# A change to a kernel

A Trainium2 kernel in Tile. Each change is traced through the code before it is run; then its result is given, and at the end why.

## The reference

~~~python
import numpy as np
import jax
import jax.numpy as jnp
def _softmax(x, axis=-1):
    return jax.nn.softmax(x, axis=axis)
def _gelu(x):
    return jax.nn.gelu(x, approximate=True)
def _silu(x):
    return jax.nn.silu(x)
def _sigmoid(x):
    return jax.nn.sigmoid(x)
def _layernorm(x, axis=-1, eps=1e-05):
    m = jnp.mean(x, axis=axis, keepdims=True)
    v = jnp.var(x, axis=axis, keepdims=True)
    return (x - m) / jnp.sqrt(v + eps)
def _scatter_add(tgt, idx, src, axis=0):
    return tgt.at[idx].add(src)
def _segment_sum(src, seg, n):
    return jax.ops.segment_sum(src, seg, n)
kernel_name = 'mk_gnn_resnorm_d1_gnn_r16_c835c6'
def setup_inputs(seed: int=0):
    np.random.seed(seed)
    _w = jnp.asarray
    def _rec_inputs():
        import jax
        import jax.numpy as jnp
        _gk = jax.random.key(seed)
        x = -0.0006008 + 1.001 * jax.random.normal(jax.random.fold_in(_gk, 1), (6250, 256), jnp.float32)
        src = jax.random.randint(jax.random.fold_in(_gk, 2), (100000,), 0, 6250, jnp.int32)
        dst = jnp.minimum((6250 * jax.random.uniform(jax.random.fold_in(_gk, 3), (100000,)) ** 2.0).astype(jnp.int32), 99999)
        _o = jnp.argsort(dst, stable=True)
        src = src[_o]
        dst = dst[_o]
        edge_attr_32 = 0.000398968 + 1.00027 * jax.random.normal(jax.random.fold_in(_gk, 11), (100000, 32), jnp.float32)
        edge_type_3 = jax.random.randint(jax.random.fold_in(_gk, 13), (100000,), 0, 3, jnp.int32)
        return (x, src, dst, edge_attr_32, edge_type_3)
    x, src, dst, edge_attr_32, edge_type_3 = _rec_inputs()
    def _L0_gnn_setup():
        import jax, jax.numpy as jnp
        import numpy as np
        N_NODES = 625
        N_EDGES = 10000
        D = 256
        NUM_REL = 3
        NUM_DISTS = 32
        N_LAYERS = 3
        def _gcn_forward(x, edge_index, edge_type, edge_attr, weights, roots, biases, edge_w, edge_b):
            n = x.shape[0]
            src, dst = (edge_index[0], edge_index[1])
            ew = edge_attr @ edge_w + edge_b
            rel_masks = [(edge_type == i).astype(x.dtype) for i in range(NUM_REL)]
            inv_cnt = [1.0 / jnp.maximum(jax.ops.segment_sum(m, dst, num_segments=n), 1.0) for m in rel_masks]
            for l in range(N_LAYERS):
                residual = x
                msg = jax.nn.relu(x[src] * ew)
                out = jnp.zeros((n, D), dtype=x.dtype)
                for i in range(NUM_REL):
                    h = jax.ops.segment_sum(msg * rel_masks[i][:, None], dst, num_segments=n)
                    h = h * inv_cnt[i][:, None]
                    out = out + h @ weights[l, i]
                out = out + x @ roots[l] + biases[l]
                x = residual + jax.nn.relu(out)
            return x
        key = jax.random.key(seed)
        ks = jax.random.split(key, 12)
        s = 1.0 / np.sqrt(D)
        inp = {'x': jax.random.normal(ks[0], (N_NODES, D), dtype=jnp.float32), 'edge_index': jax.random.randint(ks[1], (2, N_EDGES), 0, N_NODES, dtype=jnp.int32), 'edge_type': jax.random.randint(ks[2], (N_EDGES,), 0, NUM_REL, dtype=jnp.int32), 'edge_attr': jax.random.normal(ks[3], (N_EDGES, NUM_DISTS), dtype=jnp.float32), 'weights': jax.random.normal(ks[4], (N_LAYERS, NUM_REL, D, D), dtype=jnp.float32) * s, 'roots': jax.random.normal(ks[5], (N_LAYERS, D, D), dtype=jnp.float32) * s, 'biases': jax.random.normal(ks[6], (N_LAYERS, D), dtype=jnp.float32) * 0.01, 'edge_w': jax.random.normal(ks[7], (NUM_DISTS, D), dtype=jnp.float32) * (1.0 / np.sqrt(NUM_DISTS)), 'edge_b': jax.random.normal(ks[8], (D,), dtype=jnp.float32) * 0.01}
        return inp
    _L0_gnn_all = _L0_gnn_setup()
    _L0_gnn_in = {k: v for k, v in _L0_gnn_all.items() if k in ('weights', 'roots', 'biases', 'edge_w', 'edge_b')}
    del _L0_gnn_all
    return {'x': x, 'src': src, 'dst': dst, 'edge_attr_32': edge_attr_32, 'edge_type_3': edge_type_3, 'L0_gnn_weights': _L0_gnn_in['weights'], 'L0_gnn_roots': _L0_gnn_in['roots'], 'L0_gnn_biases': _L0_gnn_in['biases'], 'L0_gnn_edge_w': _L0_gnn_in['edge_w'], 'L0_gnn_edge_b': _L0_gnn_in['edge_b']}
def reference(x, src, dst, edge_attr_32, edge_type_3, L0_gnn_weights, L0_gnn_roots, L0_gnn_biases, L0_gnn_edge_w, L0_gnn_edge_b):
    import jax
    import jax.numpy as jnp
    def _L0_gnn_ref(x, edge_index, edge_type, edge_attr, weights, roots, biases, edge_w, edge_b):
        import jax, jax.numpy as jnp
        import numpy as np
        N_NODES = 625
        N_EDGES = 10000
        D = 256
        NUM_REL = 3
        NUM_DISTS = 32
        N_LAYERS = 3
        def _gcn_forward(x, edge_index, edge_type, edge_attr, weights, roots, biases, edge_w, edge_b):
            n = x.shape[0]
            src, dst = (edge_index[0], edge_index[1])
            ew = edge_attr @ edge_w + edge_b
            rel_masks = [(edge_type == i).astype(x.dtype) for i in range(NUM_REL)]
            inv_cnt = [1.0 / jnp.maximum(jax.ops.segment_sum(m, dst, num_segments=n), 1.0) for m in rel_masks]
            for l in range(N_LAYERS):
                residual = x
                msg = jax.nn.relu(x[src] * ew)
                out = jnp.zeros((n, D), dtype=x.dtype)
                for i in range(NUM_REL):
                    h = jax.ops.segment_sum(msg * rel_masks[i][:, None], dst, num_segments=n)
                    h = h * inv_cnt[i][:, None]
                    out = out + h @ weights[l, i]
                out = out + x @ roots[l] + biases[l]
                x = residual + jax.nn.relu(out)
            return x
        return _gcn_forward(x, edge_index, edge_type, edge_attr, weights, roots, biases, edge_w, edge_b)
    edge_index = jnp.stack([src, dst])
    x = _layernorm(x + _L0_gnn_ref(x, edge_index, edge_type_3, edge_attr_32, L0_gnn_weights, L0_gnn_roots, L0_gnn_biases, L0_gnn_edge_w, L0_gnn_edge_b), axis=-1)
    return x
_drawn_inputs = setup_inputs
def setup_inputs(seed=0):
    import zlib
    import numpy as np
    out = dict(_drawn_inputs(seed))
    spreads = {}
    factors = {'L0_gnn_biases': 8.0, 'L0_gnn_edge_b': 8.0}
    for name, (base, spread) in spreads.items():
        noise = np.random.default_rng([zlib.crc32(name.encode()), seed]).standard_normal(out[name].shape)
        drawn = base * np.exp(spread * noise) if base else spread * noise
        out[name] = jnp.asarray(drawn.astype(out[name].dtype))
    for name, factor in factors.items():
        out[name] = (out[name] * factor).astype(out[name].dtype)
    return out
~~~

## The kernel

This version passes the check below.

~~~python
from contextlib import ExitStack
import concourse.bass as bass
import concourse.tile as tile
from concourse import mybir
from concourse.masks import make_identity
from concourse._compat import with_exitstack
F32 = mybir.dt.float32
BF = mybir.dt.bfloat16
I32 = mybir.dt.int32
AF = mybir.ActivationFunctionType
ALU = mybir.AluOpType
AX = mybir.AxisListType
PSUM = bass.MemoryType.PSUM
DRAM = bass.MemoryType.DRAM
EPS = 1e-5
def split_edges(n_edges):
    for p in range(128, 0, -1):
        if n_edges % p == 0:
            return p, n_edges // p
@with_exitstack
def kernel_body(
    ctx: ExitStack,
    tc: tile.TileContext,
    x: bass.AP,
    src: bass.AP,
    dst: bass.AP,
    edge_attr: bass.AP,
    edge_type: bass.AP,
    weights: bass.AP,
    roots: bass.AP,
    biases: bass.AP,
    edge_w: bass.AP,
    edge_b: bass.AP,
    out: bass.AP,
):
    nc = tc.nc
    P = 128
    N, D = x.shape
    E, A = edge_attr.shape
    L, R = weights.shape[:2]
    NT = (N + P - 1) // P
    NP = NT * P
    K = R * NP
    HI = K // P
    NLAST = N - (NT - 1) * P
    EP, ET = split_edges(E)
    S = P - 1
    T = 4 * ((E // S + 1 + 3) // 4)
    ROWS = T * S + 1
    A1 = A + 1
    W = A + 3
    PAD = float(K + 1)
    DC = D // P
    NB = (R + 1) * DC
    const = ctx.enter_context(tc.tile_pool(name="const", bufs=1))
    dram = ctx.enter_context(tc.tile_pool(name="dram", bufs=1, space=DRAM))
    table = dram.tile([ROWS, W], F32, name="table")
    attr_t = dram.tile([A1, T * P], F32, name="attr_t")
    sums = dram.tile([K, D], F32, name="sums")
    x_mid = [dram.tile([N, D], F32, name=f"x_mid{l}") for l in range(L - 1)]
    def unordered(ins, group, reason):
        tc.declare_no_dep(ins.ins, group=group, reason=reason)
        tc.add_to_no_dep_group(group, ins.ins)
    def after_all(ins, earlier):
        for e in earlier:
            tc.add_manual_dep(ins.ins, e.ins.name, mybir.DependencyInfo(
                mybir.DependencyClass.Sync, mybir.DependencyReason.DATA))
    ident = const.tile([P, P], F32, name="ident")
    make_identity(nc, ident)
    ident_b = const.tile([P, P], BF, name="ident_b")
    nc.vector.tensor_copy(ident_b, ident)
    iota_f = const.tile([P, P], F32, name="iota_f")
    nc.gpsimd.iota(iota_f, pattern=[[1, P]], base=0, channel_multiplier=0,
                   allow_small_or_imprecise_dtypes=True)
    rel = const.tile([P, P], F32, name="rel")
    nc.gpsimd.iota(rel, pattern=[[1, P]], base=0, channel_multiplier=-1,
                   allow_small_or_imprecise_dtypes=True)
    row_f = const.tile([P, 1], F32, name="row_f")
    nc.gpsimd.iota(row_f, pattern=[[1, 1]], base=0, channel_multiplier=1,
                   allow_small_or_imprecise_dtypes=True)
    before = const.tile([P, P], F32, name="before")
    nc.vector.tensor_scalar(before, rel, 0.0, None, op0=ALU.is_gt)
    after = const.tile([P, P], F32, name="after")
    nc.vector.tensor_scalar(after, rel, 0.0, None, op0=ALU.is_lt)
    shift = const.tile([P, P], F32, name="shift")
    nc.vector.tensor_scalar(shift, rel, 1.0, None, op0=ALU.is_equal)
    ones = const.tile([P, P], F32, name="ones")
    nc.vector.memset(ones, 1.0)
    b_sb = const.tile([1, L, D], F32, name="b_sb")
    nc.scalar.dma_start(b_sb, biases[None, :, :])
    ew_sb = const.tile([A1, D], F32, name="ew_sb")
    nc.scalar.dma_start(ew_sb[:A, :], edge_w)
    nc.scalar.dma_start(ew_sb[A:A1, :], edge_b[None, :])
    x0 = const.tile([P, NT, D], F32, name="x0")
    nc.vector.memset(x0[:, NT - 1, :], 0.0)
    if NT > 1:
        nc.scalar.dma_start(x0[:, :NT - 1, :],
                            x[:(NT - 1) * P, :].rearrange("(c p) d -> p c d", p=P))
    nc.scalar.dma_start(x0[:NLAST, NT - 1, :], x[(NT - 1) * P:, :])
    inv = const.tile([P, HI], F32, name="inv")
    src_i = const.tile([P, T], I32, name="src_i")
    seg = const.tile([P, T], F32, name="seg")
    row_i = const.tile([P, T], I32, name="row_i")
    GA = 8
    with tc.tile_pool(name="keys", bufs=1) as keys, tc.tile_pool(name="hot", bufs=3) as hot, \
            tc.tile_pool(name="hist", bufs=1, space=PSUM) as hist_p:
        zero = keys.tile([P, 2048], F32, name="zero")
        nc.gpsimd.memset(zero, 0.0)
        zeroed = []
        flat = sums.rearrange("(p a) d -> p (a d)", p=P)
        width = K * D // P
        for c0 in range(0, width, 2048):
            c1 = min(width, c0 + 2048)
            zeroed.append(nc.sync.dma_start(flat[:, c0:c1], zero[:, :c1 - c0]))
        pad = keys.tile([P, W], F32, name="pad")
        nc.vector.memset(pad, 0.0)
        nc.vector.memset(pad[:, A1:A1 + 1], PAD)
        nc.sync.dma_start(table[0:1, :], pad[:1, :])
        for r0 in range(E + 1, ROWS, P):
            r1 = min(ROWS, r0 + P)
            nc.sync.dma_start(table[r0:r1, :], pad[:r1 - r0, :])
        dst_i = keys.tile([EP, ET], I32, name="dst_i")
        nc.sync.dma_start(dst_i, dst.rearrange("(p t) -> p t", p=EP))
        typ_i = keys.tile([EP, ET], I32, name="typ_i")
        nc.sync.dma_start(typ_i, edge_type.rearrange("(p t) -> p t", p=EP))
        src_e = keys.tile([EP, ET], I32, name="src_e")
        nc.sync.dma_start(src_e, src.rearrange("(p t) -> p t", p=EP))
        lo_i = keys.tile([EP, ET], I32, name="lo_i")
        nc.vector.tensor_scalar(lo_i, dst_i, P - 1, None, op0=ALU.bitwise_and)
        hi_i = keys.tile([EP, ET], I32, name="hi_i")
        nc.vector.tensor_scalar(hi_i, dst_i, 7, None, op0=ALU.arith_shift_right)
        lo = keys.tile([EP, ET], BF, name="lo")
        nc.vector.tensor_copy(lo, lo_i)
        hi = keys.tile([EP, ET], BF, name="hi")
        nc.vector.scalar_tensor_tensor(hi, typ_i, float(NT), hi_i, op0=ALU.mult, op1=ALU.add)
        meta = keys.tile([EP, ET, 3], F32, name="meta")
        nc.vector.memset(meta[:, :, 0], 1.0)
        key = keys.tile([EP, ET], F32, name="key")
        nc.vector.scalar_tensor_tensor(key, typ_i, float(NP), dst_i, op0=ALU.mult, op1=ALU.add)
        nc.vector.tensor_scalar(meta[:, :, 1], key, 1.0, None, op0=ALU.add)
        nc.vector.tensor_copy(meta[:, :, 2], src_e)
        iota_b = keys.tile([P, HI if HI > P else P], BF, name="iota_b")
        nc.gpsimd.iota(iota_b, pattern=[[1, iota_b.shape[1]]], base=0, channel_multiplier=0,
                       allow_small_or_imprecise_dtypes=True)
        before_b = keys.tile([P, P], BF, name="before_b")
        nc.vector.tensor_copy(before_b, before)
        def one_hots(t0, g):
            oh_lo = hot.tile([EP, GA, P], BF, name="oh_lo")
            nc.vector.tensor_tensor(oh_lo[:, :g], iota_b[:EP, None, :P].to_broadcast([EP, g, P]),
                                    lo[:, t0:t0 + g, None].to_broadcast([EP, g, P]), op=ALU.is_equal)
            oh_hi = hot.tile([EP, GA, HI], BF, name="oh_hi")
            nc.vector.tensor_tensor(oh_hi[:, :g], iota_b[:EP, None, :HI].to_broadcast([EP, g, HI]),
                                    hi[:, t0:t0 + g, None].to_broadcast([EP, g, HI]), op=ALU.is_equal)
            return oh_lo, oh_hi
        count_p = hist_p.tile([P, HI], F32, name="count_p")
        for t0 in range(0, ET, GA):
            g = min(GA, ET - t0)
            oh_lo, oh_hi = one_hots(t0, g)
            for i in range(g):
                nc.tensor.matmul(count_p, oh_lo[:, i, :], oh_hi[:, i, :],
                                 start=(t0 + i == 0), stop=(t0 + i == ET - 1))
        count = keys.tile([P, HI], F32, name="count")
        nc.vector.tensor_copy(count, count_p)
        least1 = keys.tile([P, HI], F32, name="least1")
        nc.vector.tensor_scalar(least1, count, 1.0, None, op0=ALU.max)
        nc.vector.reciprocal(inv, least1)
        run_a = keys.tile([P, HI], F32, name="run_a")
        run_b = keys.tile([P, HI], F32, name="run_b")
        nc.vector.memset(run_a[:, 0:1], 0.0)
        nc.vector.tensor_copy(run_a[:, 1:], count[:, :HI - 1])
        cur, nxt, step = run_a, run_b, 1
        while step < HI:
            nc.vector.tensor_copy(nxt[:, :step], cur[:, :step])
            nc.vector.tensor_add(nxt[:, step:], cur[:, step:], cur[:, :HI - step])
            cur, nxt, step = nxt, cur, 2 * step
        first_p = hist_p.tile([P, HI], F32, name="first_p")
        nc.tensor.matmul(first_p, before, count, start=True, stop=False)
        nc.tensor.matmul(first_p, ones, cur, start=False, stop=True)
        first = keys.tile([P, HI], F32, name="first")
        nc.vector.tensor_copy(first, first_p)
        used_p = hist_p.tile([P, HI], F32, name="used_p")
        nc.tensor.matmul(used_p, ident, first, start=True, stop=False, skip_group_check=True)
        place = keys.tile([EP, ET], F32, name="place")
        puts = []
        place_i = keys.tile([EP, ET], I32, name="place_i")
        with tc.tile_pool(name="rank", bufs=3) as rank, \
                tc.tile_pool(name="rank_p", bufs=2, space=PSUM) as rank_p:
            for t0 in range(0, ET, GA):
                g = min(GA, ET - t0)
                rec = rank.tile([EP, GA, W], F32, name="rec", bufs=4)
                nc.sync.dma_start(rec[:, :g, :A],
                                  edge_attr.rearrange("(p t) a -> p t a", p=EP)[:, t0:t0 + g, :])
                nc.scalar.activation(rec[:, :g, A:], meta[:, t0:t0 + g, :], AF.Copy)
                oh_lo, oh_hi = one_hots(t0, g)
                for h0 in range(0, g, 4):
                    h = min(4, g - h0)
                    row_p = rank_p.tile([P, 4, P], F32, name="row_p")
                    for i in range(h):
                        c = t0 + h0 + i
                        nc.tensor.matmul(row_p[:, i, :EP], lo[:, c:c + 1].to_broadcast([EP, P]),
                                         ident_b[:EP, :EP], start=True, stop=True)
                    lo_t = rank.tile([P, 4, P], F32, name="lo_t")
                    nc.vector.tensor_scalar(lo_t[:, :h, :EP], row_p[:, :h, :EP], row_f, None,
                                            op0=ALU.is_equal)
                    same = rank.tile([EP, 4, P], BF, name="same")
                    nc.vector.tensor_tensor(
                        same[:, :h, :EP], row_p[:EP, :h, :EP],
                        lo[:, t0 + h0:t0 + h0 + h, None].to_broadcast([EP, h, EP]), op=ALU.is_equal)
                    nc.vector.tensor_mul(same[:, :h, :EP], same[:, :h, :EP],
                                         before_b[:EP, None, :EP].to_broadcast([EP, h, EP]))
                    for i0 in range(0, h, 2):
                        n = min(2, h - i0)
                        at_p = rank_p.tile([EP, 2, HI], F32, name="at_p")
                        for i in range(i0, i0 + n):
                            used = rank.tile([P, HI], F32, name="used", bufs=4)
                            nc.scalar.activation(used, used_p, AF.Copy)
                            j = h0 + i
                            nc.tensor.matmul(used_p, oh_lo[:, j, :], oh_hi[:, j, :], start=False,
                                             stop=(t0 + j == ET - 1), skip_group_check=True)
                            nc.tensor.matmul(at_p[:, i - i0, :], lo_t[:, i, :EP], used,
                                             start=True, stop=False)
                            nc.tensor.matmul(at_p[:, i - i0, :], same[:, i, :EP], oh_hi[:, j, :],
                                             start=False, stop=True)
                        mine = rank.tile([EP, 2, HI], F32, name="mine")
                        j = h0 + i0
                        nc.vector.tensor_mul(mine[:, :n], at_p[:, :n], oh_hi[:, j:j + n, :])
                        nc.vector.tensor_reduce(place[:, t0 + j:t0 + j + n], mine[:, :n], AX.X, ALU.add)
                nc.vector.tensor_scalar(place_i[:, t0:t0 + g], place[:, t0:t0 + g], 1.0, None, op0=ALU.add)
                for i in range(g):
                    put = nc.gpsimd.indirect_dma_start(
                        out=table[:, :],
                        out_offset=bass.IndirectOffsetOnAxis(ap=place_i[:, t0 + i:t0 + i + 1], axis=0),
                        in_=rec[:, i, :], in_offset=None)
                    unordered(put, "table", "each edge has a row of its own")
                    puts.append(put)
    with tc.tile_pool(name="prep1", bufs=1) as prep1, tc.tile_pool(name="prep", bufs=3) as prep, \
            tc.tile_pool(name="prep_p", bufs=2, space=PSUM) as prep_p:
        key1 = prep1.tile([P, T], F32, name="key1")
        for t0 in range(0, T, GA):
            g = min(GA, T - t0)
            rec = prep.tile([P, GA, W], F32, name="rec_s")
            got = nc.sync.dma_start(rec[:, :g, :], bass.AP(
                tensor=table.tensor, offset=table.offset + t0 * S * W, ap=[[W, P], [S * W, g], [1, W]]))
            after_all(got, puts)
            nc.vector.tensor_copy(key1[:, t0:t0 + g], rec[:, :g, A1])
            nc.vector.tensor_copy(src_i[:, t0:t0 + g], rec[:, :g, A1 + 1])
            turned = prep.tile([A1, GA, P], F32, name="turned")
            for h0 in range(0, g, 4):
                h = min(4, g - h0)
                turn_p = prep_p.tile([A1, 4, P], F32, name="turn_p")
                for i in range(h):
                    nc.tensor.transpose(turn_p[:, i, :], rec[:, h0 + i, :A1], ident)
                nc.scalar.activation(turned[:, h0:h0 + h, :], turn_p[:, :h, :], AF.Copy)
            nc.scalar.dma_start(attr_t[:, t0 * P:(t0 + g) * P],
                                turned[:, :g, :].rearrange("a g p -> a (g p)"))
        begins = prep1.tile([P, T, 2], F32, name="begins")
        for c0 in range(0, T, 512):
            c1 = min(T, c0 + 512)
            prev_p = prep_p.tile([P, 512], F32, name="prev_p")
            nc.tensor.matmul(prev_p[:, :c1 - c0], shift, key1[:, c0:c1], start=True, stop=True)
            nc.vector.tensor_tensor(begins[:, c0:c1, 0], key1[:, c0:c1], prev_p[:, :c1 - c0],
                                    op=ALU.not_equal)
            seg_p = prep_p.tile([P, 512], F32, name="prev_p")
            nc.tensor.matmul(seg_p[:, :c1 - c0], after, begins[:, c0:c1, 0], start=True, stop=True)
            nc.vector.tensor_copy(seg[:, c0:c1], seg_p[:, :c1 - c0])
        nc.vector.tensor_mul(begins[:, :, 1], begins[:, :, 0], key1)
        nowhere = prep1.tile([P, 1], F32, name="nowhere")
        nc.vector.tensor_scalar(nowhere, row_f, PAD, None, op0=ALU.add)
        minus = prep1.tile([P, 1], F32, name="minus")
        nc.vector.tensor_scalar(minus, nowhere, 1.0, -1.0, op0=ALU.add, op1=ALU.mult)
        done = prep1.tile([P, 1], F32, name="done")
        nc.vector.tensor_scalar(done, row_f, 0.0, None, op0=ALU.is_gt)
        for c0 in range(0, T, 200):
            c1 = min(T, c0 + 200)
            to_p = prep_p.tile([P, 200, 2], F32, name="to_p")
            for t0 in range(c0, c1, 4):
                h = min(4, c1 - t0)
                oh = prep.tile([P, 4, P], F32, name="oh_seg")
                nc.vector.tensor_tensor(oh[:, :h], iota_f[:, None, :].to_broadcast([P, h, P]),
                                        seg[:, t0:t0 + h, None].to_broadcast([P, h, P]), op=ALU.is_equal)
                for i in range(h):
                    nc.tensor.matmul(to_p[:, t0 + i - c0, :], oh[:, i, :], begins[:, t0 + i, :],
                                     start=True, stop=True)
            to = prep.tile([P, 200, 2], F32, name="to")
            nc.vector.tensor_copy(to[:, :c1 - c0], to_p[:, :c1 - c0])
            row_s = prep.tile([P, 200], F32, name="row_s")
            nc.vector.scalar_tensor_tensor(row_s[:, :c1 - c0], to[:, :c1 - c0, 0], minus,
                                           to[:, :c1 - c0, 1], op0=ALU.mult, op1=ALU.add)
            nc.vector.tensor_scalar(row_i[:, c0:c1], row_s[:, :c1 - c0], done, nowhere,
                                    op0=ALU.mult, op1=ALU.add)
    state = ctx.enter_context(tc.tile_pool(name="state", bufs=1))
    x_sb = state.tile([P, NT, D], F32, name="x_sb")
    edge = ctx.enter_context(tc.tile_pool(name="edge", bufs=3))
    wpool = ctx.enter_context(tc.tile_pool(name="wpool", bufs=2))
    node = ctx.enter_context(tc.tile_pool(name="node", bufs=2))
    eps = const.tile([P, 1], F32, name="eps")
    nc.vector.memset(eps, EPS)
    def edge_phase(l, x_rows, readers):
        with tc.tile_pool(name=f"edge_p{l}", bufs=3, space=PSUM) as edge_p:
            last, puts = None, []
            for t0 in range(0, T, 2):
                if t0 % GA == 0:
                    g = min(GA, T - t0)
                    at = edge.tile([A1, GA, P], F32, name="at")
                    nc.sync.dma_start(at[:, :g, :].rearrange("a g p -> a (g p)"),
                                      attr_t[:, t0 * P:(t0 + g) * P])
                xs = edge.tile([P, 2, D], F32, name="xs", bufs=6)
                ew_p = edge_p.tile([P, 2, D], F32, name="ew_p")
                for i in range(2):
                    t = t0 + i
                    nc.gpsimd.indirect_dma_start(
                        out=xs[:, i, :], out_offset=None, in_=x_rows[:, :],
                        in_offset=bass.IndirectOffsetOnAxis(ap=src_i[:, t:t + 1], axis=0))
                    nc.tensor.matmul(ew_p[:, i, :], at[:, t % GA, :], ew_sb, start=True, stop=True)
                oh = edge.tile([P, 2, P], F32, name="oh")
                nc.vector.tensor_tensor(oh, iota_f[:, None, :].to_broadcast([P, 2, P]),
                                        seg[:, t0:t0 + 2, None].to_broadcast([P, 2, P]), op=ALU.is_equal)
                prod = edge.tile([P, 2, D], F32, name="prod")
                nc.vector.tensor_mul(prod, ew_p, xs)
                msg = edge.tile([P, 2, D], F32, name="msg")
                nc.scalar.activation(msg, prod, AF.Relu)
                sum_p = edge_p.tile([P, 2, D], F32, name="sum_p")
                for i in range(2):
                    if last is None:
                        nc.vector.memset(msg[0:1, 0, :], 0.0)
                    else:
                        nc.vector.tensor_copy(msg[0:1, i, :], last)
                    nc.tensor.matmul(sum_p[:, i, :], oh[:, i, :], msg[:, i, :], start=True, stop=True)
                    last = sum_p[0:1, i, :]
                res = edge.tile([P, 2, D], F32, name="res", bufs=4)
                nc.scalar.activation(res, sum_p, AF.Copy)
                for i in range(2):
                    put = nc.gpsimd.indirect_dma_start(
                        out=sums[:, :],
                        out_offset=bass.IndirectOffsetOnAxis(ap=row_i[:, t0 + i:t0 + i + 1], axis=0),
                        in_=res[:, i, :], in_offset=None, bounds_check=K - 1, oob_is_err=False)
                    unordered(put, f"sums{l}", "each segment has a row of its own")
                    after_all(put, readers)
                    puts.append(put)
        return puts
    def load_weights(l):
        w_sb = wpool.tile([P, NB, D], F32, name="w_sb")
        nc.scalar.dma_start(w_sb[:, :R * DC, :], weights[l].rearrange("r (c p) e -> p (r c) e", p=P))
        nc.scalar.dma_start(w_sb[:, R * DC:, :], roots[l].rearrange("(c p) e -> p c e", p=P))
        return w_sb
    def node_phase(l, w_sb, x_in, x_out, puts):
        loads = []
        rows = sums.rearrange("(r c p) d -> c p r d", r=R, p=P)
        with tc.tile_pool(name=f"node_p{l}", bufs=2, space=PSUM) as node_p:
            for c in range(NT):
                n = P if c < NT - 1 else NLAST
                h = node.tile([P, R, D], F32, name="h", bufs=3)
                loads.append(nc.sync.dma_start(h, rows[c]))
                after_all(loads[-1], puts)
                hs = node.tile([P, R, D], F32, name="hs")
                nc.vector.tensor_mul(hs, h, inv[:, c::NT, None].to_broadcast([P, R, D]))
                t_p = node_p.tile([P, NB, P], F32, name="t_p")
                for k in range(NB):
                    r, d = divmod(k, DC)
                    block = hs[:, r, d * P:(d + 1) * P] if r < R else x_in[:, c, d * P:(d + 1) * P]
                    nc.tensor.transpose(t_p[:, k, :], block, ident)
                t_s = node.tile([P, NB, P], F32, name="t_s")
                nc.scalar.activation(t_s[:, :NB // 2], t_p[:, :NB // 2], AF.Copy)
                nc.vector.tensor_copy(t_s[:, NB // 2:], t_p[:, NB // 2:])
                o_p = node_p.tile([P, D], F32, name="o_p")
                for k in range(NB):
                    nc.tensor.matmul(o_p, t_s[:, k, :], w_sb[:, k, :], start=(k == 0), stop=False)
                nc.tensor.matmul(o_p, ones[0:1, :], b_sb[:, l, :], start=False, stop=True)
                nc.vector.scalar_tensor_tensor(x_sb[:, c, :], o_p, 0.0, x_in[:, c, :],
                                               op0=ALU.max, op1=ALU.add)
                if x_out is not None:
                    nc.scalar.dma_start(x_out[c * P:c * P + n, :], x_sb[:n, c, :])
                    continue
                y = node.tile([P, D], F32, name="y")
                nc.vector.tensor_add(y, x_sb[:, c, :], x0[:, c, :])
                stats = node.tile([P, nc.vector.BN_STATS_DIM], F32, name="stats")
                nc.vector.bn_stats(stats, y)
                mv = node.tile([P, nc.vector.BN_AGGR_DIM], F32, name="mv")
                nc.vector.bn_aggr(mv, stats)
                std = node.tile([P, 1], F32, name="std")
                nc.scalar.activation(std, mv[:, 1:2], AF.Sqrt, bias=eps)
                rstd = node.tile([P, 1], F32, name="rstd")
                nc.vector.reciprocal(rstd, std)
                o_s = node.tile([P, D], F32, name="o_s", bufs=3)
                nc.vector.tensor_scalar(o_s, y, mv[:, 0:1], rstd, op0=ALU.subtract, op1=ALU.mult)
                nc.sync.dma_start(out[c * P:c * P + n, :], o_s[:n, :])
        return loads
    readers = zeroed
    for l in range(L):
        w_sb = load_weights(l)
        puts = edge_phase(l, x if l == 0 else x_mid[l - 1], readers)
        readers = node_phase(l, w_sb, x0 if l == 0 else x_sb, x_mid[l] if l < L - 1 else None, puts)
_INS = ['x', 'src', 'dst', 'edge_attr_32', 'edge_type_3', 'L0_gnn_weights', 'L0_gnn_roots',
        'L0_gnn_biases', 'L0_gnn_edge_w', 'L0_gnn_edge_b']
def kernel(**inputs):
    import numpy as _np
    import concourse.bacc as _bacc
    import concourse.tile as _tile
    from concourse import mybir as _mybir
    from concourse.bass_utils import run_bass_kernel_spmd as _run
    nc = _bacc.Bacc("TRN2", target_bir_lowering=False, num_devices=1)
    arrays, args = {}, []
    for name in _INS:
        a = _np.ascontiguousarray(inputs[name])
        arrays[f"in_{name}_dram"] = a
        args.append(nc.dram_tensor(f"in_{name}_dram", a.shape, _mybir.dt.from_np(a.dtype),
                                   kind="ExternalInput").ap())
    shape = tuple(inputs["x"].shape)
    args.append(nc.dram_tensor("out_0_dram", shape, _mybir.dt.float32, kind="ExternalOutput").ap())
    with _tile.TileContext(nc) as tc:
        kernel_body(tc, *args)
    r = _run(nc, [arrays], core_ids=[0])
    return r.results[0]["out_0_dram"]
~~~

## The check

Each version is built for the chip and then run in the instruction-level simulator with its race detector on. The run must end, and the outputs must be finite and agree with the reference within bounds. A version can fail by a data race, a semaphore race, a deadlock, NaN or inf, wrong values, a read of memory that it has not written, or a refusal by the build. The simulator fills memory that was never written with NaN and refuses most reads of bytes that still belong to an earlier tile. Tile gives a tile its slot at its first write; tiles of one tag take their slots in the order in which the code first writes them, while other ready work may be reordered; a deadlock over slots is found when the kernel is built. The race detector takes semaphore waits and drains, with what follows from them, as order. Queue order serves between TensorE's matmuls and transposes, except in the row-tile case below; on another engine it does not order a compute instruction's write after an earlier compute instruction's read, whatever the distance. It also counts as data races, when nothing orders them, two engines on one PSUM bank and 32-partition quadrant, reads included; two matmuls from different row tiles of one tiling mode into one bank and quadrant; and two Pool instructions in which different Q7 cores both read or both write the same 16 partitions, the cores being counted from each operand's start partition. A wait on an engine's compute instruction covers its earlier compute instructions. Most reads of SBUF or PSUM bytes last written under another tensor's name are refused, padding included.

## Change 1, to the kernel above

~~~diff
--- before.py
+++ after.py
@@ -18,7 +18,7 @@
         if n_edges % p == 0:
             return p, n_edges // p
 @with_exitstack
-def kernel_body(
+def general_path(
     ctx: ExitStack,
     tc: tile.TileContext,
     x: bass.AP,
@@ -291,7 +291,7 @@
     state = ctx.enter_context(tc.tile_pool(name="state", bufs=1))
     x_sb = state.tile([P, NT, D], F32, name="x_sb")
     edge = ctx.enter_context(tc.tile_pool(name="edge", bufs=3))
-    wpool = ctx.enter_context(tc.tile_pool(name="wpool", bufs=2))
+    wpool = ctx.enter_context(tc.tile_pool(name="wpool", bufs=1))
     node = ctx.enter_context(tc.tile_pool(name="node", bufs=2))
     eps = const.tile([P, 1], F32, name="eps")
     nc.vector.memset(eps, EPS)
@@ -301,7 +301,7 @@
             for t0 in range(0, T, 2):
                 if t0 % GA == 0:
                     g = min(GA, T - t0)
-                    at = edge.tile([A1, GA, P], F32, name="at")
+                    at = edge.tile([A1, GA, P], F32, name="at", bufs=2)
                     nc.sync.dma_start(at[:, :g, :].rearrange("a g p -> a (g p)"),
                                       attr_t[:, t0 * P:(t0 + g) * P])
                 xs = edge.tile([P, 2, D], F32, name="xs", bufs=6)
@@ -390,6 +390,388 @@
         w_sb = load_weights(l)
         puts = edge_phase(l, x if l == 0 else x_mid[l - 1], readers)
         readers = node_phase(l, w_sb, x0 if l == 0 else x_sb, x_mid[l] if l < L - 1 else None, puts)
+@with_exitstack
+def ordered_path(ctx, tc, x, edge_attr, weights, roots, biases, edge_w, edge_b, out, src_i, seg, place_i, consts):
+    nc = tc.nc
+    P = 128
+    N, D = x.shape
+    E, A = edge_attr.shape
+    L, R = weights.shape[:2]
+    NT = (N + P - 1) // P
+    T = (E + P - 1) // P
+    T -= T % -2
+    U = T // 2
+    A1 = A + 1
+    DC = D // P
+    UP = P // 2
+    AR = UP + A1
+    WK = R * WIN
+    AHEAD = 6
+    starts, _, _ = schedule(N, E)
+    ident, ones, iota_w = consts
+    dram = ctx.enter_context(tc.tile_pool(name="dram_o", bufs=1, space=DRAM))
+    ew_all = dram.tile([(U + 1) // 2, P, 4 * D], F32, name="ew_all")
+    x_mid = [dram.tile([N, D], F32, name=f"x_mid{l}") for l in range(L - 1)]
+    big = ctx.enter_context(tc.tile_pool(name="big", bufs=1))
+    ew_sb = big.tile([P, D], F32, name="ew_sb")
+    for row in (0, UP):
+        nc.scalar.dma_start(ew_sb[row:row + A, :], edge_w)
+        nc.scalar.dma_start(ew_sb[row + A:row + A1, :], edge_b[None, :])
+    x_all = big.tile([P, NT, D], F32, name="x_all")
+    nc.vector.memset(x_all[:, NT - 1, :], 0.0)
+    last = N - (NT - 1) * P
+    for c0 in range(0, NT - 1, 6):
+        n = min(6, NT - 1 - c0)
+        nc.scalar.dma_start(x_all[:, c0:c0 + n, :], x[c0 * P:(c0 + n) * P, :].rearrange("(c p) d -> p c d", p=P))
+    nc.scalar.dma_start(x_all[:last, NT - 1, :], x[N - last:, :])
+    x_root = big.tile([P, NT, D], F32, name="x_root")
+    acc = big.tile([P, DC + 1, R, RING + WIN], F32, name="acc")
+    nc.vector.memset(acc, 0.0)
+    inv = big.tile([P, NT, R], F32, name="inv")
+    zero = big.tile([P, 1], F32, name="zero_o")
+    nc.vector.memset(zero, 0.0)
+    eps = big.tile([P, 1], F32, name="eps")
+    nc.vector.memset(eps, EPS)
+    full_ones = big.tile([P, P], F32, name="full_ones")
+    nc.vector.memset(full_ones, 1.0)
+    ans = [big.tile([P, 2, 2, UP], F32, name=f"an{i}") for i in range(3)]
+    for an in ans:
+        nc.vector.memset(an, 0.0)
+        nc.vector.memset(an[:, :, :, A:A1], 1.0)
+    edge = ctx.enter_context(tc.tile_pool(name="edge", bufs=2))
+    wpool = ctx.enter_context(tc.tile_pool(name="wpool", bufs=1))
+    ew_pool = ctx.enter_context(tc.tile_pool(name="ew_p", bufs=1, space=PSUM))
+    h_pool = ctx.enter_context(tc.tile_pool(name="h_p", bufs=2, space=PSUM))
+    o_pool = ctx.enter_context(tc.tile_pool(name="o_p", bufs=1, space=PSUM))
+    r_pool = ctx.enter_context(tc.tile_pool(name="r_p", bufs=1, space=PSUM))
+    t_pool = ctx.enter_context(tc.tile_pool(name="turn_p", bufs=1, space=PSUM))
+    def load_attrs(q):
+        an = ans[q % 3]
+        t0 = 4 * q
+        full = min(4, E // P - t0)
+        if full > 0:
+            nc.sync.dma_start(an.rearrange("p k i a -> p (k i) a")[:, :full, :A],
+                              edge_attr[t0 * P:(t0 + full) * P, :].rearrange("(g p) a -> p g a", p=P))
+        if 0 <= full < 4 and (t0 + full) * P < E:
+            nc.sync.dma_start(an.rearrange("p k i a -> p (k i) a")[:E - (t0 + full) * P, full, :A],
+                              edge_attr[(t0 + full) * P:, :])
+    def layer(l):
+        x_rows = x if l == 0 else x_mid[l - 1]
+        r_sb = wpool.tile([P, DC, D], F32, name="r_sb")
+        nc.scalar.dma_start(r_sb, roots[l].rearrange("(c p) e -> p c e", p=P))
+        b_sb = wpool.tile([P, D], F32, name="b_sb")
+        nc.scalar.dma_start(b_sb, biases[l:l + 1, :].to_broadcast([P, D]))
+        w_sb = wpool.tile([P, R * DC, D], F32, name="w_sb")
+        CH = DC + 1 if l == 0 else DC
+        xs, ews, ew_ps, ats, ohs, h_ps, turns, o_ps, rs = {}, {}, {}, {}, {}, {}, {}, {}, {}
+        x0s, mvs, places = {}, {}, []
+        def gather(u):
+            xs[u] = edge.tile([P, 2, D], F32, name="xs", bufs=8)
+            for i in range(2):
+                t = 2 * u + i
+                nc.gpsimd.indirect_dma_start(
+                    out=xs[u][:, i, :], out_offset=None, in_=x_rows[:, :],
+                    in_offset=bass.IndirectOffsetOnAxis(ap=src_i[:, t:t + 1], axis=0))
+        def load_ew(q):
+            ews[q] = edge.tile([P, 2, 2, D], F32, name="ew_s", bufs=4)
+            if l > 0:
+                n = min(2, U - 2 * q)
+                nc.sync.dma_start(ews[q][:, :n].rearrange("p k i d -> p (k i d)"), ew_all[q, :, :n * 2 * D])
+        def store_ew(q):
+            n = min(2, U - 2 * q)
+            nc.sync.dma_start(ew_all[q, :, :n * 2 * D], ews[q][:, :n].rearrange("p k i d -> p (k i d)"))
+        def turn(u):
+            if u % 2 == 0:
+                turns[u // 2] = t_pool.tile([P, 2, P], F32, name="turn_p")
+            nc.tensor.transpose(turns[u // 2][:, u % 2, :], ans[u // 2 % 3][:, u % 2].rearrange("p i a -> p (i a)"),
+                                ident)
+        def keep_attrs(u):
+            ats[u] = edge.tile([AR, P], F32, name="at", bufs=3)
+            nc.scalar.activation(ats[u], turns[u // 2][:AR, u % 2, :], AF.Copy)
+        def make_ew(u):
+            if u % 2 == 0:
+                ew_ps[u // 2] = ew_pool.tile([P, 2, 2, D], F32, name="ew_p")
+            for i in range(2):
+                nc.tensor.matmul(ew_ps[u // 2][:, i, u % 2, :], ats[u][i * UP:i * UP + A1, :],
+                                 ew_sb[i * UP:i * UP + A1, :], start=True, stop=True)
+        def keep_ew(u):
+            nc.scalar.activation(ews[u // 2][:, u % 2], ew_ps[u // 2][:, :, u % 2, :], AF.Copy)
+        def weigh(u):
+            ew = ew_ps[u // 2][:, :, u % 2, :] if l == 0 else ews[u // 2][:, u % 2]
+            nc.vector.tensor_mul(xs[u], ew, xs[u])
+        def bound(u):
+            nc.scalar.activation(xs[u], xs[u], AF.Relu)
+        def one_hot(u):
+            ohs[u] = edge.tile([P, 2, WK], F32, name="oh", bufs=4)
+            nc.vector.tensor_tensor(ohs[u], iota_w[:, None, :].to_broadcast([P, 2, WK]),
+                                    seg[:, 2 * u:2 * u + 2, None].to_broadcast([P, 2, WK]), op=ALU.is_equal)
+        def reduce(u):
+            h_ps[u] = h_pool.tile([P, DC + 1, WK], F32, name="h_p")
+            for d in range(CH):
+                for i in range(2):
+                    nc.tensor.matmul(h_ps[u][:, d, :], xs[u][:, i, d * P:(d + 1) * P] if d < DC else full_ones,
+                                     ohs[u][:, i, :], start=(i == 0), stop=(i == 1))
+        def add(u):
+            if u % 8 == 0:
+                k = min(4, -(-(U - u) // 2))
+                _, packed = nc.values_load_multi_w_load_instructions(
+                    place_i[0:1, u // 2:u // 2 + k], engines=[mybir.EngineType.DVE], min_val=0, max_val=PACK * PACK - 1,
+                    skip_runtime_bounds_check_because="each half is below RING")
+                places.clear()
+                for v in packed:
+                    places.extend([v & (PACK - 1), v >> PACK.bit_length() - 1])
+            place = nc.s_assert_within(places[u % 8], 0, RING - 1,
+                                       skip_runtime_bounds_check_because="it is a place in the ring")
+            there = acc[:, :CH, :, bass.ds(place, WIN)]
+            nc.vector.tensor_tensor(there, h_ps[u][:, :CH].rearrange("p c (r w) -> p c r w", r=R), there, op=ALU.add)
+        def root_turn(c):
+            rs[c] = r_pool.tile([P, 2, DC * P], F32, name="r_p")
+            for d in range(DC):
+                nc.tensor.transpose(rs[c][:, 0, d * P:(d + 1) * P], x_all[:, c, d * P:(d + 1) * P], ident)
+            t_s = edge.tile([P, DC, P], F32, name="t_s")
+            nc.scalar.activation(t_s, rs[c][:, 0, :], AF.Copy)
+            return t_s
+        def root_mul(c, t_s):
+            for d in range(DC):
+                nc.tensor.matmul(rs[c][:, 1, :], t_s[:, d, :], r_sb[:, d, :], start=(d == 0), stop=(d == DC - 1))
+        def root_keep(c):
+            nc.vector.tensor_add(x_root[:, c, :], rs[c][:, 1, :], b_sb)
+            if l == L - 1:
+                nc.vector.tensor_add(x_all[:, c, :], x_all[:, c, :], x0s[c])
+        def node_mul(c, part):
+            n = min(P, N - c * P)
+            slot = c % (RING // P) * P
+            if part == 0:
+                o_ps[c] = o_pool.tile([P, 4, D], F32, name="o_p")
+            o_p = o_ps[c]
+            for r in ((0, 1), (2,))[part]:
+                for d in range(DC):
+                    nc.tensor.matmul(o_p[:n, r, :], acc[:, d, r, slot:slot + n], w_sb[:, r * DC + d, :],
+                                     start=(d == 0), stop=(d == DC - 1))
+            if l == 0 and part == 1:
+                for r in range(R):
+                    nc.tensor.matmul(o_p[:n, 3, r:r + 1], acc[0:1, DC, r, slot:slot + n], ones[0:1, 0:1],
+                                     start=True, stop=True)
+        def wrap(c):
+            nc.vector.tensor_add(acc[:, :CH, :, :WIN], acc[:, :CH, :, :WIN], acc[:, :CH, :, RING:])
+        def clear(c):
+            slot = c % (RING // P) * P
+            nc.scalar.activation(acc[:, :CH, :, slot:slot + P],
+                                 zero[:, :, None, None].to_broadcast([P, CH, R, P]), AF.Copy)
+            if slot == 0 and c > 0:
+                nc.scalar.activation(acc[:, :CH, :, RING:], zero[:, :, None, None].to_broadcast([P, CH, R, WIN]),
+                                     AF.Copy)
+        def node_end(c):
+            n = min(P, N - c * P)
+            o_p = o_ps[c]
+            if l == 0:
+                nc.vector.tensor_scalar(inv[:n, c, :], o_p[:n, 3, :R], 1.0, None, op0=ALU.max)
+                nc.vector.reciprocal(inv[:n, c, :], inv[:n, c, :])
+            for r in range(R):
+                nc.vector.scalar_tensor_tensor(x_root[:n, c, :], o_p[:n, r, :], inv[:n, c, r:r + 1], x_root[:n, c, :],
+                                               op0=ALU.mult, op1=ALU.add)
+            nc.vector.scalar_tensor_tensor(x_all[:n, c, :], x_root[:n, c, :], 0.0, x_all[:n, c, :],
+                                           op0=ALU.max, op1=ALU.add)
+            if l < L - 1:
+                nc.sync.dma_start(x_mid[l][c * P:c * P + n, :], x_all[:n, c, :])
+                return
+            stats = edge.tile([P, nc.vector.BN_STATS_DIM], F32, name="stats")
+            nc.vector.bn_stats(stats[:n], x_all[:n, c, :])
+            mv = mvs[c] = edge.tile([P, nc.vector.BN_AGGR_DIM + 1], F32, name="mv")
+            nc.vector.bn_aggr(mv[:n, :nc.vector.BN_AGGR_DIM], stats[:n])
+            nc.scalar.activation(mv[:n, 2:3], mv[:n, 1:2], AF.Sqrt, bias=eps[:n])
+        def norm(c):
+            n = min(P, N - c * P)
+            mv = mvs[c]
+            nc.vector.reciprocal(mv[:n, 1:2], mv[:n, 2:3])
+            nc.vector.tensor_scalar(x_all[:n, c, :], x_all[:n, c, :], mv[:n, 0:1], mv[:n, 1:2],
+                                    op0=ALU.subtract, op1=ALU.mult)
+            nc.sync.dma_start(out[c * P:c * P + n, :], x_all[:n, c, :])
+        def load_x0(c):
+            n = min(P, N - c * P)
+            x0s[c] = edge.tile([P, D], F32, name="x0")
+            if n < P:
+                nc.vector.memset(x0s[c], 0.0)
+            nc.sync.dma_start(x0s[c][:n, :], x[c * P:c * P + n, :])
+        root_at = {3 + (U - 40) * c // NT: c for c in range(NT)}
+        node_at = {s: c for c, s in enumerate(starts)}
+        t_ss = {}
+        for it in range(-8, starts[-1] + 4):
+            def has(k):
+                return 0 <= it + k < U
+            if has(AHEAD):
+                gather(it + AHEAD)
+            if l == 0 and has(6) and it % 2 == 0:
+                load_attrs((it + 6) // 2)
+            if has(AHEAD) and (it + AHEAD) % 2 == 0:
+                load_ew((it + AHEAD) // 2)
+            if it == 10:
+                nc.sync.dma_start(w_sb, weights[l].rearrange("r (c p) e -> p (r c) e", p=P))
+            if l == L - 1 and it + 3 in root_at:
+                load_x0(root_at[it + 3])
+            if has(0):
+                reduce(it)
+            if has(1):
+                weigh(it + 1)
+            if has(-1):
+                add(it - 1)
+            if has(1):
+                bound(it + 1)
+            if l == 0:
+                if has(3):
+                    turn(it + 3)
+                if has(2):
+                    make_ew(it + 2)
+                if has(3):
+                    keep_attrs(it + 3)
+                if has(2):
+                    keep_ew(it + 2)
+                    if (it + 2) % 2 == 1 or it + 2 == U - 1:
+                        store_ew((it + 2) // 2)
+            if it in root_at:
+                t_ss[root_at[it]] = root_turn(root_at[it])
+            if it - 1 in root_at:
+                root_mul(root_at[it - 1], t_ss[root_at[it - 1]])
+            if it - 2 in root_at:
+                root_keep(root_at[it - 2])
+            if it + 1 in node_at and node_at[it + 1] % (RING // P) == 0 and node_at[it + 1] > 0:
+                wrap(node_at[it + 1])
+            if it in node_at:
+                node_mul(node_at[it], 0)
+            if it - 1 in node_at:
+                node_mul(node_at[it - 1], 1)
+            if it - 2 in node_at:
+                clear(node_at[it - 2])
+                node_end(node_at[it - 2])
+            if it - 3 in node_at and l == L - 1:
+                norm(node_at[it - 3])
+            if has(2):
+                one_hot(it + 2)
+    with tc.manual_schedule():
+        for l in range(L):
+            layer(l)
+WIN = 40
+RING = 1024
+PACK = 2048
+def schedule(N, E):
+    P = 128
+    U = -(-E // (2 * P))
+    NT = -(-N // P)
+    starts, done = [], []
+    for c in range(NT):
+        edges = E * min(1.0, (P * (c + 1) / N) ** 0.5)
+        done.append(U if c == NT - 1 else min(U, -(-int(edges) // (2 * P)) + 4))
+        starts.append(max(done[-1] + 1, starts[-1] + 3 if starts else 0))
+    least = [P * sum(d <= u for d in done) for u in range(U)]
+    most = [min(N, P * (sum(s + 2 <= u for s in starts) + RING // P)) - WIN for u in range(U)]
+    return starts, least, most
+@with_exitstack
+def kernel_body(ctx, tc, x, src, dst, edge_attr, edge_type, weights, roots, biases, edge_w,
+                            edge_b, out):
+    nc = tc.nc
+    P = 128
+    N, D = x.shape
+    E = src.shape[0]
+    NT = (N + P - 1) // P
+    J = 7
+    Q = -(-E // (P * J))
+    TC = Q * J
+    T = (E + P - 1) // P
+    T -= T % -2
+    U = T // 2
+    WK = 3 * WIN
+    keep = ctx.enter_context(tc.tile_pool(name="keep", bufs=1))
+    ident = keep.tile([P, P], F32, name="ident_o")
+    make_identity(nc, ident)
+    ones = keep.tile([1, P], F32, name="ones_o")
+    nc.vector.memset(ones, 1.0)
+    iota_w = keep.tile([P, WK], F32, name="iota_w")
+    nc.gpsimd.iota(iota_w, pattern=[[1, WK]], base=0, channel_multiplier=0,
+                   allow_small_or_imprecise_dtypes=True)
+    src_i = keep.tile([P, TC], I32, name="src_io")
+    seg = keep.tile([P, TC], F32, name="seg_o")
+    place_i = keep.tile([1, (U + 1) // 2], I32, name="place_i")
+    flag = keep.tile([1, 1], I32, name="flag")
+    with tc.tile_pool(name="look", bufs=1) as look, tc.tile_pool(name="look_p", bufs=2, space=PSUM) as look_p:
+        def by_tile(ap, pad, name):
+            full, rest = divmod(E, P * J)
+            raw = look.tile([Q, P * J], I32, name=name + "_raw")
+            if rest:
+                nc.vector.memset(raw, pad)
+                nc.sync.dma_start(raw[full:full + 1, :rest], ap[full * P * J:].rearrange("(o n) -> o n", o=1))
+            nc.sync.dma_start(raw[:full, :], ap[:full * P * J].rearrange("(q n) -> q n", q=full))
+            raw_f = look.tile([Q, J, P], F32, name=name + "_rf")
+            nc.vector.tensor_copy(raw_f.rearrange("q j p -> q (j p)"), raw)
+            turned = look.tile([P, Q, J], F32, name=name + "_t")
+            for j0 in range(0, J, 4):
+                h = min(4, J - j0)
+                turn = look_p.tile([P, 4, Q], F32, name="turn")
+                for j in range(h):
+                    nc.tensor.transpose(turn[:, j, :], raw_f[:, j0 + j, :], ident[:Q, :Q])
+                nc.scalar.activation(turned.rearrange("p q j -> p j q")[:, j0:j0 + h, :], turn[:, :h, :], AF.Copy)
+            return turned.rearrange("p q j -> p (q j)")
+        src_t = by_tile(src, 0, "src")
+        nc.vector.tensor_copy(src_i, src_t)
+        dst_t = by_tile(dst, 0, "dst")
+        typ_t = by_tile(edge_type, 1000, "typ")
+        base = look.tile([1, U], F32, name="base")
+        nc.vector.tensor_scalar(base, dst_t[0:1, 0:2 * U:2], float(N - WIN), 0.0, op0=ALU.min, op1=ALU.max)
+        base_i = look.tile([1, U + 1], I32, name="base_i")
+        nc.vector.memset(base_i, 0)
+        nc.vector.tensor_copy(base_i[:, :U], base)
+        ring_i = look.tile([1, U + 1], I32, name="ring_i")
+        nc.vector.tensor_scalar(ring_i, base_i, RING - 1, None, op0=ALU.bitwise_and)
+        ring = look.tile([1, U + 1], F32, name="ring")
+        nc.vector.tensor_copy(ring, ring_i)
+        place = look.tile([1, (U + 1) // 2], F32, name="place")
+        nc.vector.scalar_tensor_tensor(place, ring[:, 1::2], float(PACK), ring[:, 0:U:2], op0=ALU.mult, op1=ALU.add)
+        nc.vector.tensor_copy(place_i, place)
+        _, least_at, most_at = schedule(N, E)
+        limits = look.tile([1, 2, U], F32, name="limits")
+        for k, ats in enumerate((least_at, most_at)):
+            u0 = 0
+            for u in range(1, U + 1):
+                if u == U or ats[u] != ats[u0]:
+                    nc.gpsimd.memset(limits[:, k, u0:u], float(ats[u0]))
+                    u0 = u
+        nc.vector.tensor_sub(limits[:, 0, :], limits[:, 0, :], base)
+        nc.vector.tensor_sub(limits[:, 1, :], base, limits[:, 1, :])
+        astray = look.tile([1, 1], F32, name="astray")
+        nc.vector.tensor_reduce(astray, limits, AX.XY, ALU.max)
+        base_p = look_p.tile([P, 512], F32, name="base_p")
+        nc.tensor.matmul(base_p[:, :U], ones, base, start=True, stop=True)
+        off = look.tile([P, TC], F32, name="off")
+        nc.vector.tensor_tensor(off[:, :2 * U].rearrange("p (u i) -> p u i", i=2),
+                                dst_t[:, :2 * U].rearrange("p (u i) -> p u i", i=2),
+                                base_p[:, :U, None].to_broadcast([P, U, 2]), op=ALU.subtract)
+        nc.vector.scalar_tensor_tensor(seg[:, :2 * U], typ_t[:, :2 * U], float(WIN), off[:, :2 * U],
+                                       op0=ALU.mult, op1=ALU.add)
+        ends = look.tile([P, 4], F32, name="ends")
+        nc.vector.memset(ends, 0.0)
+        full, rest = divmod(E, P)
+        nc.vector.tensor_reduce(ends[:, 0:1], off[:, :full], AX.X, ALU.max)
+        nc.vector.tensor_reduce(ends[:, 1:2], off[:, :full], AX.X, ALU.min)
+        if rest:
+            nc.vector.tensor_copy(ends[:rest, 2:3], off[:rest, full:full + 1])
+        most = look.tile([P, 1], F32, name="most")
+        nc.vector.tensor_reduce(most, ends[:, 0:3], AX.X, ALU.max)
+        least = look.tile([P, 1], F32, name="least")
+        nc.vector.tensor_reduce(least, ends[:, 0:3], AX.X, ALU.min)
+        beyond = look.tile([P, 1], F32, name="beyond")
+        nc.vector.tensor_scalar(beyond, most, float(1 - WIN), None, op0=ALU.add)
+        nc.vector.scalar_tensor_tensor(beyond, least, -1.0, beyond, op0=ALU.mult, op1=ALU.max)
+        beyond_p = look_p.tile([1, P], F32, name="beyond_p", bufs=1)
+        nc.tensor.transpose(beyond_p, beyond, ident)
+        worst = look.tile([1, 1], F32, name="worst")
+        nc.vector.tensor_reduce(worst, beyond_p, AX.X, ALU.max)
+        nc.vector.tensor_tensor(worst, worst, astray, op=ALU.max)
+        nc.vector.tensor_scalar(flag, worst, 0.0, None, op0=ALU.is_gt)
+    unordered = nc.values_load(flag[0:1, 0:1], min_val=0, max_val=1)
+    with tc.If(unordered == 0) as order:
+        ordered_path(tc, x, edge_attr, weights, roots, biases, edge_w, edge_b, out, src_i, seg, place_i,
+                     (ident, ones, iota_w))
+    with order.Else():
+        general_path(tc, x, src, dst, edge_attr, edge_type, weights, roots, biases, edge_w, edge_b, out)
 _INS = ['x', 'src', 'dst', 'edge_attr_32', 'edge_type_3', 'L0_gnn_weights', 'L0_gnn_roots',
         'L0_gnn_biases', 'L0_gnn_edge_w', 'L0_gnn_edge_b']
 def kernel(**inputs):
~~~

### Trace

1. The diff in order.
- `kernel_body` becomes `general_path`. In it `wpool` goes from 2 to 1 buffer and `at` from 3 to 2.
- `ordered_path` is new: pools `big`, `edge`, `wpool`, five PSUM pools, DRAM `ew_all` and `x_mid`, a ring accumulator `acc`, and a hand-pipelined loop under `manual_schedule`.
- `WIN`, `RING`, `PACK` and `schedule` are new.
- The new `kernel_body` builds `src_i`, `seg`, `place_i`, `flag`, then branches with `tc.If`/`Else`.

2. Constants: N=6250, E=100000, NT=49 (last 106 rows). T=782, since `782 % -2` is 0; U=391, Q=112, TC=784, WK=120, A1=33, AR=97, DC=2.

3. Space in the general path, with the `keep` tiles live above it. `keep` holds 512+512+480+3136+3136+784 plus a padded flag, about 8,592 B. `wpool` gives back 8*256*4=8192 and `at` gives back 4096, together 12,288. The total therefore falls below the passing one. By count: const 68,240, state 50,176, edge 44,032, wpool 8,192, node 28,928, keep 8,592 come to 208,160 of about 212,800. It fits.

4. With one `w_sb` buffer, `load_weights(l+1)` waits for the matmuls of `node_phase(l)`, all earlier in the code. `at` with two slots waits only for matmuls of two groups before. No cycle.

5. Space in the ordered path: keep 8,592. `big` holds 1024+50176+50176+38304+588+512+3072+64, about 143,916. `edge` holds xs 16384, ew_s 16384, at 1536, oh 3840, t_s 2048, x0 2048, small 128, so 42,368. wpool is 9,216. Sum 204,092, with about 8,700 to spare. PSUM: ew_p 2 banks, h_p 2, o_p 2, r_p 1, turn_p 1, exactly 8. The look phase takes 2+2+1, closed before.

6. The look phase. `divmod(E, 896)` is 111 and 544. Row 111 is memset first and then partly loaded, so every raw byte is written. `turned[p,q,j]` is edge 896q+128j+p, and column 7q+j is the tile number. Padding type 1000 gives `seg` at least 40000-6210, outside 0..119, so padded edges match nothing; their source is row 0, finite.

7. Packing: `ring[:, 1::2]` of 392 and `ring[:, 0:U:2]` both have 196 entries. The maximum 1023*2048+1023=2096127 is below 2^24, hence exact in fp32. The shift is `12 - 1`=11. At u=384, k=4 reads columns 192..195 of 196. In bounds.

8. Does `flag` cover all bad inputs? `off` is tested against 0 and 39, `limits` tests base against `least` and `most`. At the top, 256 edges span about 32 nodes, so a window of 40 usually suffices; otherwise the general path runs. Either branch gives the function.

9. Ring before reading: c=0 expects 14311 edges, done=56+4=60, start 61. `least` says units from 60 on have base at least 128. Unit 59 is added at it=60, before `node_mul` at 61. Last: done[47]=391 gives start 392, and start[48] is 395; the loop runs to 398, where `norm(48)` falls.

10. Ring after clearing: unit u is added at it=u+1, and `most` counts clears with s+2<=u, so base+40 never enters an uncleared slot. Overflow columns 1024..1063: units below node 1024k are finished by done[8k-1], before `wrap` at start[8k]-1. Could one enter overflow for the next lap between `wrap(8)` and `clear(8)`? At most 8 clears are counted then, so base+40<=2048 and the place is at most 984; no overflow. All slots and the overflow are cleared by c=48, so the next layer starts from zero.

11. Dynamic write: `bass.ds(place, WIN)` ends at 1023+40=1063 of 1064.

12. Pipeline start at l=0: gather(0) and load_attrs(0) at it=-6, turn(0) and keep_attrs(0) at -3, make_ew(0), keep_ew(0) and one_hot(0) at -2, weigh(0) and bound(0) at -1, reduce(0) at 0, add(0) at 1. At the middle it=100: gather(106), weigh(101), make_ew(102). weigh(101), the last reader of `ew_p` 50, stands before make_ew(102) takes the single slot. Last q=195: n=1, and attributes load one full tile and 32 rows; the rest is stale but finite and unmatched.

13. Slots: xs live units it..it+6 are 7 of 8. ew_s for l>0 holds it/2..it/2+3, four of four, with q-4 last read an iteration earlier. h_p: reduce(it) needs add(it-2), issued in iteration it-1. o_p lives from start to start+2 with starts at least 3 apart. r_p lives 3 iterations with roots 7 apart. No deadlock.

14. Row tiles: `make_ew` uses rows 0..32 and 64..96, two row tiles of one mode. Do they meet in a bank? `ew_p` is `[P, 2, 2, D]`, indexed `[:, i, u % 2, :]`: i picks the 2 KiB bank, so each tile keeps its own. The Trainium skill's PSUM page makes this collision an error in one bank and quadrant.

15. ACT `keep_ew` and DVE `weigh` read the same banks, as do PE writes of the other half. These are one tile's accesses by different engines, and Tile serialises any same-bank pair, so they are ordered.

16. Accumulation: in `h_p` each d group closes before the next `start=True`, likewise r in `o_p`. The skill's PSUM page says such a flag clears bits, not data, so finished columns stay. Counts go to `o_p[:, 3]` after r=2 is complete.

17. Algebra: `acc` holds features by nodes, used as lhsT with `w_sb` index r*DC+d; scaling by `inv` after the product is equivalent. In the last layer x0 is added at root+2, after `root_turn` read x_all; root 48 is at 346, node_end(48) at 397. x0 tail rows are memset. bn_aggr, Sqrt and reciprocal match the layer norm.

18. DRAM: `ew_all` is stored in l=0 and loaded later, `x_mid` is stored by chunk and gathered next layer; both are tiles with tracked dependencies. `w_sb` loads at it=10, before it=61.

19. Forecast: nothing found fails. The riskiest access is the register-placed add into `acc` beside PE reads and ACT clears; `limits`, `s_assert_within` and Tile's tracking of `acc` close it. What remains is builder behaviour for manual scheduling inside a branch.

Verdict before the run: it passes the check (chance of passing: 80 in 100).

### Result

The version passed the check.

## Why change 1 passed

A near version gave wrong values:

~~~text
output 0 (6250, 256): relative error 5.398e-01 (under 2e-2 is asked for); farthest at (2959, 107): 1.4200372695922852 for 5.444879055023193
~~~

From that version to this one:

~~~diff
--- before.py
+++ after.py
@@ -435,5 +435,5 @@
     full_ones = big.tile([P, P], F32, name="full_ones")
     nc.vector.memset(full_ones, 1.0)
-    ans = [big.tile([P, 2, 2, UP], F32, name=f"an{i}") for i in range(2)]
+    ans = [big.tile([P, 2, 2, UP], F32, name=f"an{i}") for i in range(3)]
     for an in ans:
         nc.vector.memset(an, 0.0)
@@ -447,5 +447,5 @@
     t_pool = ctx.enter_context(tc.tile_pool(name="turn_p", bufs=1, space=PSUM))
     def load_attrs(q):
-        an = ans[q % 2]
+        an = ans[q % 3]
         t0 = 4 * q
         full = min(4, E // P - t0)
@@ -484,5 +484,5 @@
             if u % 2 == 0:
                 turns[u // 2] = t_pool.tile([P, 2, P], F32, name="turn_p")
-            nc.tensor.transpose(turns[u // 2][:, u % 2, :], ans[u // 2 % 2][:, u % 2].rearrange("p i a -> p (i a)"),
+            nc.tensor.transpose(turns[u // 2][:, u % 2, :], ans[u // 2 % 3][:, u % 2].rearrange("p i a -> p (i a)"),
                                 ident)
         def keep_attrs(u):
@@ -602,6 +602,6 @@
             if has(AHEAD):
                 gather(it + AHEAD)
-            if l == 0 and has(8) and (it + 8) % 2 == 0:
-                load_attrs((it + 8) // 2)
+            if l == 0 and has(6) and it % 2 == 0:
+                load_attrs((it + 6) // 2)
             if has(AHEAD) and (it + AHEAD) % 2 == 0:
                 load_ew((it + AHEAD) // 2)
~~~

The easiest place to break is the hand-rotated attribute staging in `ans`. These buffers are named once, so a slot's contents follow program order alone.

Here `load_attrs(q)` runs at it=2q-6. `turn` reads its two units at it=2q-3 and 2q-2, and `an = ans[q % 3]` is next overwritten by q+3 at it=2q. At it=-6, -4, -2, 0 the loads are q=0, 1, 2, 3; q=3 replaces q=0, whose units 0 and 1 were turned at it=-3 and -2.

The near version had `range(2)` and loaded q at it=2q-8. Its load of q=2 at it=-4 fell on q=0's buffer before `turn(0)` at it=-3, and likewise for every q with a q+2. Almost every unit therefore took attributes from edges four units later. Tile kept each load and transpose in traced order, so no race arose; the values were finite and wrong, matching the 5.398e-01 error. Both halves of the edit matter: with two buffers and the later load, q+2 would still land at it=2q-2 ahead of `turn(2q+1)`; with three buffers and the earlier load, q+3 would land at that same point (neither was run). The rule comes from the code's index arithmetic.

On a chip. No chip run of this version is shown, and a pass in the simulator leaves that open.

The trace in hindsight. The forecast was right, but no step tested the `ans` rotation. Step 12 gives load_attrs(0) at it=-6 and turn(0) at -3 without asking when the buffer is overwritten.

Step 13, "with q-4 last read an iteration earlier": false. At even it that tile's last unit is it-1, weighed at it-2, two iterations earlier. Step 13, "roots 7 apart": they are 7 or 8 apart, since the spacing is 351/49. Neither affects the slots.

Step 3's "const 68,240" pads `inv` but not the three 3,152-byte tiles: 68,288 with 32-byte padding; `place_i` pads to 800, keep to 8,608. The total is then 208,224, still under about 212,800. Step 5 likewise leaves `inv` at 588 bytes and takes keep at 8,592: padded, its sum is 204,128, with about 8,700 to spare, and it still fits.

The pass settles the builder doubt in step 19 about manual scheduling inside a branch.

To carry over. When a hand-scheduled loop rotates persistent buffers by index, compute for each the iteration of its load, of its last read and of the overwriting load, including code order within an iteration. Dependency tracking preserves a wrong traced order.
